# A change to a kernel

A Trainium2 kernel in raw Bass for eight cores. Each change is traced through the code before it is run; then its result is given, and at the end why.

## The inputs

From the reference program:

~~~python
kernel_name = 'mk_seq_preln_d1_jaxref_1024_ed2715'
def setup_inputs(seed: int = 0):
    np.random.seed(seed)
    _w = jnp.asarray
    def _L0_attn_setup():
        import jax, jax.numpy as jnp
        import numpy as np
        B, S, E, H = (2, 2048, 1024, 16)
        D = E // H
        key = jax.random.key(seed)
        ks = jax.random.split(key, 8)
        hidden_states = jax.random.normal(ks[0], (B, S, E), dtype=jnp.float32)
        Wq = jax.random.normal(ks[1], (E, E), dtype=jnp.float32) * 0.02
        Wk = jax.random.normal(ks[2], (E, E), dtype=jnp.float32) * 0.02
        Wv = jax.random.normal(ks[3], (E, E), dtype=jnp.float32) * 0.02
        bq = jnp.zeros((E,), jnp.float32)
        bk = jnp.zeros((E,), jnp.float32)
        bv = jnp.zeros((E,), jnp.float32)
        eye = jnp.eye(E, dtype=jnp.float32)
        Wfq = eye + jax.random.normal(ks[4], (E, E), dtype=jnp.float32) * 0.02
        Wfk = eye + jax.random.normal(ks[5], (E, E), dtype=jnp.float32) * 0.02
        bfq = jnp.zeros((E,), jnp.float32)
        bfk = jnp.zeros((E,), jnp.float32)
        return dict(hidden_states=hidden_states, Wq=Wq, bq=bq, Wk=Wk, bk=bk, Wv=Wv, bv=bv, Wfq=Wfq, bfq=bfq, Wfk=Wfk, bfk=bfk)
    _L0_attn_in = _L0_attn_setup()
    def _L0_ffn_setup():
        import jax, jax.numpy as jnp
        import numpy as np
        HIDDEN = 1024
        INNER = 4096
        def _weight_quant(w):
            scale = 1.0 / jnp.clip(jnp.mean(jnp.abs(w)), 1e-05)
            wq = jnp.clip(jnp.round(w * scale), -1.0, 1.0) / scale
            return w + jax.lax.stop_gradient(wq - w)
        def _act_quant(x):
            scale = 127.0 / jnp.clip(jnp.max(jnp.abs(x), axis=-1, keepdims=True), 1e-05)
            xq = jnp.clip(jnp.round(x * scale), -128.0, 127.0) / scale
            return x + jax.lax.stop_gradient(xq - x)
        def _bitlinear(x, w):
            return jnp.einsum('bsi,oi->bso', _act_quant(x), _weight_quant(w))
        key = jax.random.key(seed)
        k0, k1, k2, k3 = jax.random.split(key, 4)
        x = jax.random.normal(k0, (4, 2048, HIDDEN), dtype=jnp.float32)
        w_gate = jax.random.normal(k1, (INNER, HIDDEN), dtype=jnp.float32) / np.sqrt(HIDDEN)
        w_up = jax.random.normal(k2, (INNER, HIDDEN), dtype=jnp.float32) / np.sqrt(HIDDEN)
        w_down = jax.random.normal(k3, (HIDDEN, INNER), dtype=jnp.float32) / np.sqrt(INNER)
        return {'x': x, 'w_gate': w_gate, 'w_up': w_up, 'w_down': w_down}
    _L0_ffn_in = _L0_ffn_setup()
    _d = {
        "L0_attn_hidden_states": _L0_attn_in["hidden_states"],
        "L0_attn_Wq": _L0_attn_in["Wq"],
        "L0_attn_bq": _L0_attn_in["bq"],
        "L0_attn_Wk": _L0_attn_in["Wk"],
        "L0_attn_bk": _L0_attn_in["bk"],
        "L0_attn_Wv": _L0_attn_in["Wv"],
        "L0_attn_bv": _L0_attn_in["bv"],
        "L0_attn_Wfq": _L0_attn_in["Wfq"],
        "L0_attn_bfq": _L0_attn_in["bfq"],
        "L0_attn_Wfk": _L0_attn_in["Wfk"],
        "L0_attn_bfk": _L0_attn_in["bfk"],
        "L0_ffn_w_gate": _L0_ffn_in["w_gate"],
        "L0_ffn_w_up": _L0_ffn_in["w_up"],
        "L0_ffn_w_down": _L0_ffn_in["w_down"],
    }
    _x0 = _d["L0_attn_hidden_states"]
    _d["L0_attn_hidden_states"] = jax.random.normal(jax.random.fold_in(jax.random.key(seed), 1), (4, 4096, 1024), dtype=_x0.dtype)
    del _x0
    return _d
~~~

## The kernel

This version passes the check below. Parts that the changes do not touch are left out, as marked.

~~~python
import numpy as np
import ml_dtypes
import concourse.bass as bass
import concourse.mybir as mybir
from concourse.bass_utils import run_bass_kernel_spmd
from contextlib import ExitStack
F32 = mybir.dt.float32
F16 = mybir.dt.float16
BF16 = mybir.dt.bfloat16
I32 = mybir.dt.int32
F8 = mybir.dt.float8e4
AX = mybir.AxisListType.X
ALU = mybir.AluOpType
ACTF = mybir.ActivationFunctionType
bfd = ml_dtypes.bfloat16
D = 1024
CH = D // 128
DI = 4096
NPAIR = 8
PSTR = 130
EPS = 1e-5
TQ = 16
TKV = 32
NQ = TQ * 128
ROUND32 = 12582912.0
ROUND16 = 1536.0
DEFER = 5
NE = 8
NWST = 4
NWF = 3
NP1 = 10
NRET = 3
NPRE = 3
LAG = 3
NXF = 6
PAIR0 = 2
NPT = 3
FIRST_D = (4, 4)
class Token:
    def __init__(self, name):
        self.name = name
        self.sem = None
        self.val = None
class Program:
    COUNT = {"tensor": "cPE", "vector": "cDV", "scalar": "cAC",
             "gpsimd": "cGP"}
    def __init__(self):
        self.lists = {"tensor": [], "vector": [], "scalar": [], "sync": [],
                      "gpsimd": []}
        self.tokens = {}
        self.count = {}
    def at(self, *name):
        if name not in self.tokens:
            self.tokens[name] = Token(name)
        return self.tokens[name]
    def put(self, eng, fn, after=(), done=None, sem=None):
        by = 16 if sem else 1
        sem = sem or (self.COUNT[eng] if done else None)
        if sem:
            self.count[sem] = self.count.get(sem, 0) + by
        if done:
            tok = self.at(*done)
            assert tok.val is None, done
            tok.sem, tok.val = sem, self.count[sem]
        self.lists[eng].append((fn, tuple(a for a in after if a), sem, by))
    def run(self, eng, e, sems):
        seen = {}
        for fn, after, sem, by in self.lists[eng]:
# ... lines 69 to 82 left out
def build_nc():
    nc = bass.Bass("TRN2", target_bir_lowering=False,
                   dynamic_dma_scratch_size=1024)
    P = Program()
    at = P.at
    def ext(name, shape, dt=F32):
        return nc.dram_tensor(name, shape, dt, kind="ExternalInput")
# ... lines 90 to 96 left out
    y_out = nc.dram_tensor("y", [NQ, D], F32, kind="ExternalOutput")
    s_eq = nc.dram_tensor("s_eq", [TQ * D, 128], BF16, kind="Internal")
    s_hq = nc.dram_tensor("s_hq", [2 * DI, 128], BF16, kind="Internal")
    top = [1152]
    def region(size):
        top[0] += size
        assert top[0] <= 229344, top[0]
        return top[0] - size
    def sb(name, n, dt, off):
        return nc.alloc_sbuf_tensor_at(name, [128, n], dt, offset=off)
# ... lines 107 to 114 left out
    identb = sb("identb", 128, BF16, rSM)
# ... lines 116 to 151 left out
    hqs = sb("hqs", DI, BF16, rLG)
# ... lines 153 to 157 left out
    NEQ = len(eqs)
# ... lines 159 to 180 left out
    def hqT_at(t, c):
        if t % 3 < 2:
            b = (hqTa, hqTb)[t % 3]
        else:
            b, c = (hqTc, hqTd)[c // 16], c % 16
        return b, c * 128
    def hqT_half(t, k):
        b, o = hqT_at(t, 16 * k)
        return b[:, o:o + 2048]
    def wd_q(r, c):
        return wd8[:, r * 16 * D:(r + 1) * 16 * D].rearrange(
            "p (j i) -> p j i", i=D)[:, :, 512 * c:512 * c + 512]
    def wsum(k):
        return wsm[:, k * 8192:(k + 1) * 8192].rearrange(
            "p (j i) -> p j i", i=512)
    MORD = (3, 5, 4, 2, 1, 7, 6)
    M_L = {1: (0, 0), 2: (1, 0), 3: (0, 0), 4: (1, 1), 5: (0, 1), 6: (1, 0),
           7: (0, 1)}
    M_R = {1: wsum(0), 2: wd_q(0, 0), 3: wsum(1), 4: wsum(2), 5: wd_q(1, 1),
           6: wd_q(0, 1), 7: wd_q(1, 0)}
    M_W = {1: ("ws", 0, 7), 2: None, 3: ("ws", 1, 7), 4: ("ws", 2, 7),
           5: None, 6: ("ws", 3, 7), 7: ("ws", 4, 7)}
    M_E = {1: 3, 2: 2, 3: None, 4: None, 5: 1, 6: 5, 7: 4}
    M_C = {1: [(0, 0, 1), (1, 1, 1)], 2: [(1, 0, 1), (1, 1, -1)],
           3: [(0, 1, 1), (1, 1, 1)], 4: [(0, 0, 1), (1, 0, 1)],
           5: [(0, 0, -1), (0, 1, 1)], 6: [(1, 1, 1)], 7: [(0, 0, 1)]}
    M_LAST = {}
# ... lines 208 to 210 left out
    def y_done(t, h):
        if t < 2 * PAIR0:
            return at("y", t, h)
        return at("yp", t // 2, M_LAST[t % 2, h], t % 2, h)
    def hqT_free(t):
        if t < 2 * PAIR0:
            return at("down", t, 1)
        return at("M", t // 2, MORD[-1])
    def down_at(t):
        if t == TQ:
            return [("P", TQ // 2 - 1, MORD)]
        if t < 2 * PAIR0 + 2:
            return [("D", k) for k in
                    {4: (1,), 5: (2, 3)}.get(t, ())]
        p = t // 2 - 1
        n = 4 if t < TQ - 2 else 2
        return [("P", p, MORD[n:] if t % 2 else MORD[:n])]
    def xf(t, a=0, b=D):
        s = t % NXF
        r = xr if s < 4 else xr2
        s = s % 4
        return r[:, s * D + a:s * D + b]
    def xT_of(i):
        return xTs[i if i < NE else (i - NE) % 5]
    def vraw(i):
        return vra[:, i * D:(i + 1) * D] if i < 4 else vrb[i - 4][...]
    sems = {}
    st = ExitStack()
    ps = st.enter_context(nc.psum_tensor("ps", [128, 4096], F32))
    AB = [ps[:, 0:1024], ps[:, 1024:2048]]
    G = [ps[:, 0:512], ps[:, 512:1024]]
    U = [ps[:, 1024:1536], ps[:, 1536:2048]]
    T = ps[:, 2048:2560]
    Tb, Th = T.bitcast(BF16), T.bitcast(F16)
    KB = [ps[:, 2560:3072], ps[:, 3072:3584], ps[:, 3584:4096]]
    def pe(fn, after=(), done=None):
        P.put("tensor", fn, after, done)
    def dv(fn, after=(), done=None):
        P.put("vector", fn, after, done)
    def ac(fn, after=(), done=None):
        P.put("scalar", fn, after, done)
    def gp(fn, after=(), done=None):
        P.put("gpsimd", fn, after, done)
    def sp(sem, out, in_, after=(), done=None):
        P.put("sync", lambda e: e.dma_start(out, in_), after, done, sem)
    def spt(sem, out, in_, after=(), done=None):
        P.put("sync", lambda e: e.dma_start(out, in_, transpose=True), after,
              done, sem)
    def acd(sem, out, in_, after=(), done=None):
        P.put("scalar", lambda e: e.dma_start(out, in_), after, done, sem)
    chunks = []
    wnat3 = wnat[...].rearrange("p (j d) -> p j d", d=D)
    def rows(name, j, dst):
        return (name, j, w_in[name].ap()[j * 128:(j + 1) * 128, :],
                lambda s: s, dst[:, j * D:(j + 1) * D])
    def block(b, h):
        return ("wk", 2 * b + h,
                w_in["wk"].ap()[h * 512:(h + 1) * 512,
                                b * 256:(b + 1) * 256]
                .rearrange("(j p) c -> p j c", p=128),
                lambda s: s.rearrange("p (j c) -> p j c", c=256),
                wnat3[:, 4 * h:4 * h + 4, b * 256:(b + 1) * 256])
    chunks += [rows("wvT", j, wv) for j in range(CH)]
    chunks += [rows("wfkT", j, wfT) for j in range(CH)]
    chunks += [block(b, h) for b in range(4) for h in range(2)]
    for j in range(CH):
        chunks += [rows("wq", j, wnat), rows("wfqT", j, wfT)]
    NV = 24
    chunk_id = {(c[0], c[1]): n for n, c in enumerate(chunks)}
    def cast_of(name, j):
        return at("cast", chunk_id[name, j])
    def slot_of(n):
        return stage[:, (n % 8) * D:(n % 8 + 1) * D]
    def load_chunk(n):
        name, j, src, view, _ = chunks[n]
        sp(f"dS{n % 8}", view(slot_of(n)), src,
           [at("cast", n - 8) if n >= 8 else None], ("chunk", n))
    def on_dve(n):
        return n >= 8 and (n % 2 == 0 if n < NV else n % 4 != 3)
    def cast_chunk(n, engs="va"):
        name, j, _, view, o_ = chunks[n]
        if ("v" if on_dve(n) else "a") not in engs:
            return
        i_ = view(slot_of(n))
        after = [at("chunk", n)]
        if n >= NV:
            after.append(at("BK"))
        if on_dve(n):
            dv(lambda e: e.tensor_copy(o_, i_), after, ("cast", n))
        else:
            ac(lambda e: e.activation(o_, i_, ACTF.Copy, bias=0.0, scale=1.0),
               after, ("cast", n))
    WI = [wg_in, wu_in, wd_in]
    def unit_src(w, u):
        if w < 2:
            c, h = u // 2, u % 2
            return WI[w].ap()[c * 128:(c + 1) * 128, h * 2048:(h + 1) * 2048]
        return wd_in.ap()[u * 256:(u + 1) * 256, :].rearrange(
            "(c p) i -> p c i", p=128)
    def unit_dst(w, u):
        return (wg8, wu8, wd8)[w][:, u * 2048:(u + 1) * 2048]
    kept = list(range(16 - NRET, 16))
    rest = list(range(16 - NRET))
    units = [(1, 1, u) for u in rest + kept] + [(1, 0, u) for u in rest]
    units += [(2, 1, u) for u in kept] + [(1, 0, u) for u in kept]
    own = [(2, 1, u) for u in rest] + [(2, 0, u) for u in kept + rest]
    for u in range(NP1):
        own[4 * u + 3:4 * u + 3] = [(1, 2, u)]
    units += own
    NA = len(units)
    units += [(1, 2, u) for u in range(NP1, 16)]
    units += [(2, 2, u) for u in kept + rest]
    unit_id = {k: n for n, k in enumerate(units)}
    cq_slot = {5 + m: m for m in range(9)}
    slot_len = [4 + (4 if i >= NE else 0) +
                (4 if i in cq_slot or TQ <= i < TKV - DEFER else 0)
                for i in range(TKV - 2)]
    slot_units = {i: [] for i in range(TKV)}
    for n in range(NPRE, NA):
        want = sum(slot_len[:4]) + (n + 1 - NPRE) * sum(slot_len[4:]) / (
            NA - NPRE)
        slot_units[next(i for i in range(TKV - 2) if sum(
            slot_len[:i + 1]) >= want - 1e-6)].append(n)
    unit_slot = {n: i for i, l in slot_units.items() for n in l}
    wslot_of, k = [], 0
    for n, (ps_, w, u) in enumerate(units):
        if w < 2 and u in kept:
            wslot_of.append(None)
# ... lines 339 to 343 left out
    before = {}
    for n, s in enumerate(wslot_of):
# ... lines 346 to 348 left out
        before[n] = at("unit", earlier[-1]) if earlier else None
    last_x = max(m for m in range(len(units)) if wslot_of[m] == NWST - 1)
    def wslot(n):
        s = wslot_of[n]
        if s is None:
            k = units[n][2] - 16 + NRET
            return keep[units[n][1]][:, k * 2048:(k + 1) * 2048]
        return wst[:, s * 2048:(s + 1) * 2048]
    ready = {0: [at("CQ", 8)], 1: [at("cast", len(chunks) - 1),
                                   at("cast", len(chunks) - 2)]}
    def unit_load(n, put=None):
        ps_, w, u = units[n]
        dst = wslot(n)
        if w == 2:
            dst = dst.rearrange("p (c i) -> p c i", i=D)
        if w == 2 and ps_ == 2 and u in kept:
            return
        if wslot_of[n] is None:
            if ps_ == 1:
                (put or sp)(f"dR{w}{u}", dst, unit_src(w, u), ready[w], ("wld", n))
            return
        (put or sp)(f"dW{wslot_of[n]}", dst, unit_src(w, u), [before[n]],
                    ("wld", n))
    def unit_gp(n):
        ps_, w, u = units[n]
        if ps_ == 2:
            b = wslot(n)
            gp(lambda e: e.tensor_scalar(
                b, b, msum[:, 4 + w:5 + w], ROUND32, op0=ALU.mult,
                op1=ALU.add),
                [at("unit", unit_id[1, w, u]) if u in kept else
                 at("wld", n), at("scale", w)], ("usc", n))
# ... lines 381 to 404 left out
    def mean_dv1(w):
        dv(lambda e: e.reduce_sum(msum[:, w:w + 1],
                                  absc[:, 16 * w:16 * w + 16], axis=AX),
           [at("unit", unit_id[1, w, 15])], ("msum", w))
    def mean_pe(w, tfree):
        pe(lambda e: e.matmul(T[:, 0:1], ones[...], msum[:, w:w + 1],
                              start=True, stop=True),
           [at("msum", w), tfree], ("MN", w))
    def mean_dv2(w):
        dv(lambda e: e.tensor_scalar(
            msum[:, 12 + w:13 + w], T[:, 0:1], 1.0 / (D * DI), EPS,
            op0=ALU.mult, op1=ALU.max), [at("MN", w)], ("mean", w))
        dv(lambda e: e.reciprocal(msum[:, 4 + w:5 + w],
                                  msum[:, 12 + w:13 + w]),
           [at("mean", w)], ("scale", w))
        f = 1.0 / 127.0 if w < 2 else 1.0
        dv(lambda e: e.tensor_scalar(
            msum[:, 8 + w:9 + w], msum[:, 12 + w:13 + w], f, None,
            op0=ALU.mult), [at("mean", w)], ("deq", w))
# ... lines 424 to 431 left out
    def xsrc(i):
        t, src = (i, x_oth) if i < TQ else (i - TQ, x_own)
        return src.ap()[t * 128:(t + 1) * 128, :]
# ... lines 435 to 438 left out
    item_bank = {}
    def item(key, lhs, rhs, after, done, freed, bank=None):
        b = item_no[0] % 2 if bank is None else bank
        item_no[0] += 1
# ... lines 443 to 453 left out
    def w_rhs(w):
        return lambda c, h: w[:, c * D + 512 * h:c * D + 512 * h + 512]
    def x_lhs(i):
        x = xT_of(i)
        return lambda c: x[:, c * 128:c * 128 + 128]
    def bank4(i):
        return ps[:, 1024 * i:1024 * i + 512].bitcast(BF16)
    def pe_xt4(i):
        for c in range(CH):
            pe(lambda e, c=c: e.transpose(
                bank4(i)[:, c * 128:(c + 1) * 128],
                xh[:, c * 128:(c + 1) * 128], identb[...]),
               [at("XH", i), at("ids")] if c == 0 else (),
               ("XT", i) if c == CH - 1 else None)
    def pe_v4(i, j):
        for h in range(2):
            pe(lambda e, h=h: e.matmul(
                ps[:, 1024 * i + 512 * h:1024 * i + 512 * h + 512],
                xT_of(i)[:, j * 128:j * 128 + 128],
                wv[:, j * D + 512 * h:j * D + 512 * h + 512],
                start=(j == 0), stop=(j == CH - 1)),
               [at("XTe", i), cast_of("wvT", j)] if h == 0 else (),
               ("V", i) if h == 1 and j == CH - 1 else None)
# ... lines 477 to 486 left out
    def brep_lhs(k):
        return lambda c: brep[:, k * D + c * 128:k * D + c * 128 + 128]
    t_free = [at("VR", 2)]
    def pe_xt(i):
        for c in range(CH):
            pe(lambda e, c=c: e.transpose(
                Tb[:, c * 128:(c + 1) * 128], xh[:, c * 128:(c + 1) * 128],
                identb[...]),
               [at("XH", i), at("ids"), t_free[0]] if c == 0 else (),
               ("XT", i) if c == CH - 1 else None)
        t_free[0] = at("XTe", i)
    def pe_kv(i):
        s = i % 2
        for pr in range(NPAIR):
            o = KB[pr // 3][:, PSTR * (pr % 3):PSTR * (pr % 3) + 129]
            pe(lambda e, pr=pr, o=o: e.matmul(
                o, ek[:, s * D + pr * 128:s * D + pr * 128 + 128],
                vst[:, s * 1040 + pr * PSTR:s * 1040 + pr * PSTR + 129],
                start=(i == 0 and pr % 3 == 0),
                stop=(i == TKV - 1 and pr in (2, 5, 7))),
               [at("VC", i), at("VR", 2), at("VR", 3)] if pr == 0 else (),
               ("KV", i) if pr == NPAIR - 1 else None)
    def pe_k(i):
        item(("K", i), x_lhs(i), w_rhs(wck),
             [at("XTe", i), at("CKe", 7), at("CKe", 6)], ("K", i),
             at("TK", i))
    def pe_v(i):
        item(("V", i), x_lhs(i), w_rhs(wv),
             [at("XTe", i)], ("V", i), at("VR" if i < NE else "VC", i))
    def pe_q(t, bank=None):
        item(("Q", t), x_lhs(TQ + t), w_rhs(wcq), [at("CQe", 7)], ("Q", t),
             at("TQ", t), bank)
    def pe_cq(m):
        if m < 8:
            item(("CQ", m), lambda c: wnat[:, c * D + m * 128:
                                           c * D + m * 128 + 128],
                 w_rhs(wfT), [cast_of("wq", 7), cast_of("wfqT", 7)],
                 ("CQ", m), at("CQe", m))
        else:
            item(("CQ", 8), brep_lhs(1), w_rhs(wfT), [at("brep", 1)],
                 ("CQ", 8), at("CQe", 8))
# ... lines 528 to 542 left out
    for i in range(TKV):
# ... lines 544 to 551 left out
        if i in mean_at:
            mean_pe(mean_at[i], t_free[0])
            t_free[0] = at("mean", mean_at[i])
        if i == TKV - 1:
            pe_q(late_q[0])
# ... lines 557 to 564 left out
    pe_q(late_q[1])
    def pe_ctx(t, part, bank, free):
        prs = range(3 * part, min(3 * part + 3, NPAIR))
        for k, pr in enumerate(prs):
            pe(lambda e, k=k, pr=pr: e.matmul(
                bank[:, PSTR * k:PSTR * k + PSTR],
                eld[t % 2][:, pr * 128:pr * 128 + 128],
                kvs[:, pr * PSTR:pr * PSTR + PSTR],
                start=(k == 0), stop=(pr in (2, 5, 7))),
               [at("eld", t), at("kvs", 0), at("kvs", 2), free]
               if k == 0 else (),
               ("ctx", t, part) if pr in (2, 5, 7) else None)
    def pe_at(t):
        for c in range(CH):
            pe(lambda e, c=c: e.transpose(
                Th[:, c * 128:(c + 1) * 128], aq16[:, c * 128:(c + 1) * 128],
                identh[...]),
               [at("aq16", t), t_free[0]] if c == 0 else (),
               ("AT", t) if c == CH - 1 else None)
        t_free[0] = at("aqT", t)
    def pe_down(t, h):
        for c in range(32):
            b, o = hqT_at(t, c)
            pe(lambda e, c=c, b=b, o=o: e.matmul(
                KB[1 + h], b[:, o:o + 128],
                wd8[:, c * D + 512 * h:c * D + 512 * h + 512],
                start=(c == 0), stop=(c == 31)),
               [at("hqT", t, c // 16), at("unit", unit_id[2, 2, c // 2]),
                at("y", t - 1, h) if t else at("cm", LAG + 1, 1 + h)],
               ("down", t, h) if c == 31 else None)
    m_free = [at("y", 2 * PAIR0 - 1, 0), at("y", 2 * PAIR0 - 1, 1)]
    m_bank, m_no = {}, [0]
    def pe_m(p, m):
        k = m_no[0] % 2
        m_no[0] += 1
        m_bank[p, m] = KB[1 + k]
        a, r = M_L[m]
        l_ = hqT_half(2 * p + a, r)
        ts = (2 * p, 2 * p + 1) if m in (4, 2, 1, 7, 6) else (2 * p,)
        after = [m_free[k]] + [at("hqT", t, h) for t in ts for h in range(2)]
        after.append(at(*M_W[m]) if p == PAIR0 and M_W[m] else None)
        after.append(at("e", p, M_E[m], 1) if M_E[m] else None)
        for c in range(16):
            pe(lambda e, c=c: e.matmul(
                KB[1 + k], l_[:, c * 128:c * 128 + 128], M_R[m][:, c, :],
                start=(c == 0), stop=(c == 15)),
               after if c == 0 else (), ("M", p, m) if c == 15 else None)
        a, h, _ = M_C[m][-1]
        m_free[k] = at("yp", p, m, a, h)
    def pe_downs(t):
        for d in down_at(t):
            if d[0] == "D":
                pe_down(d[1], 0)
                pe_down(d[1], 1)
            else:
                for m in d[2]:
                    pe_m(d[1], m)
    for p in range(3):
        pe_ctx(0, p, KB[p], None)
    pe_q(late_q[2])
    pe_q(late_q[3], 0)
    pe_q(late_q[4], 1)
    pe_at(0)
    gfree = {0: [at("TQ", late_q[3])], 1: [at("TQ", late_q[3])]}
    ufree = {0: [at("TQ", late_q[4])], 1: [at("TQ", late_q[4])]}
    def hqe(t, g):
        return ("hqT", t, g // 2) if g % 2 else ("hqe", t, g)
    def pe_hqt(t, g):
        for c in range(CH):
            o = g * D + c * 128
            pe(lambda e, c=c, o=o: e.transpose(
                Tb[:, c * 128:(c + 1) * 128], hqs[:, o:o + 128], identb[...]),
               [at("hq", t, g), t_free[0]] if c == 0 else (),
               ("HT", t, g) if c == CH - 1 else None)
        t_free[0] = at(*hqe(t, g))
    def pe_half(t, oc, out, w8, after, done):
        a = aqT[:, (t % 2) * D:(t % 2 + 1) * D]
        for c in range(CH):
            pe(lambda e, c=c: e.matmul(
                out, a[:, c * 128:c * 128 + 128],
                w8[:, c * DI + 512 * oc:c * DI + 512 * oc + 512],
                start=(c == 0), stop=(c == CH - 1)),
               after if c == 0 else (), done if c == CH - 1 else None)
    WL = max(unit_id[2, w, u] for w in range(2) for u in range(16))
    def ctx_bank(t, part):
        return KB[part] if t <= LAG + 1 else (KB[0], T, KB[0])[part]
    for t in range(TQ):
        if 0 < t <= LAG:
            for k in range(3):
                pe_ctx(t + 1, k, KB[k], at("cm", t, 2) if k == 0 else None)
        for oc in range(8):
            b = oc % 2
            pe_half(t, oc, G[b], wg8,
                    gfree[b] + [at("aqT", t), at("unit", WL)], ("G", t, oc))
            pe_half(t, oc, U[b], wu8, ufree[b], ("U", t, oc))
            gfree[b], ufree[b] = [at("silu", t, oc)], [at("h", t, oc)]
            if t == 1 and oc == 1:
                mean_pe(2, t_free[0])
                t_free[0] = at("mean", 2)
            if oc == 0 and (t == 0 or LAG < t < TQ - 1):
                pe_ctx(t + 1, 0, KB[0], at("cm", t, 2))
                if t == 0:
                    pe_ctx(t + 1, 1, KB[1], None)
                    pe_ctx(t + 1, 2, KB[2], None)
                else:
                    pe_ctx(t + 1, 1, T, t_free[0])
                    t_free[0] = at("cm", t + 1, 1)
            if LAG < t < TQ - 1 and oc == 1:
                pe_ctx(t + 1, 2, KB[0], at("cm", t + 1, 0))
            if 0 < t <= NPT and 2 <= oc < 6:
                pe_hqt(t - 1, oc - 2)
            if t + 1 < TQ and oc == 6:
                pe_at(t + 1)
            if (t, oc) == FIRST_D:
                pe_down(0, 0)
                pe_down(0, 1)
        pe_downs(t)
    pe_downs(TQ)
    def load_x(i):
        s = i % 4
        sp(f"dX{s}", xr[:, s * D:(s + 1) * D], xsrc(i),
           [at("XH", i - 4) if i >= 4 else None], ("x", i))
    def load_bias(n, dst, done, after=()):
        sp("dC" + n, dst[...], b_in[n].ap().rearrange("(a d) -> a d", a=1)
           .broadcast_to([128, D]), after, done)
    sp("dC0", identb[...], id_b.ap())
    sp("dC0", identh[...], id_h.ap(), (), ("ids",))
    load_x(0)
    load_x(1)
    load_chunk(0)
    load_chunk(1)
    load_x(2)
    load_chunk(2)
    load_chunk(3)
    load_x(3)
    for n in range(4, 8):
        load_chunk(n)
    for i in range(4, NE):
        load_x(i)
    sp("dC2", b8[:, 0:CH], bk8.ap())
    sp("dC2", b8[:, CH:2 * CH], bq8.ap(), (), ("b8",))
    for n in range(8, NV):
        load_chunk(n)
    load_bias("bfk", bkc, ("bfk",))
    for n in range(4):
        unit_load(n)
    for n in range(NV, NV + 8):
        load_chunk(n)
    unit_load(4)
    def load_xf(t):
        if t < 4:
            free = at("XH", TKV - 4 + t)
        elif t < NXF:
            free = at("unit", last_x)
        else:
            free = at("yst", t - NXF)
        s = t % NXF
        sp(f"dX{s}" if s < 4 else f"dF{s}", xf(t), xsrc(TQ + t), [free],
           ("x2in", t))
    for i in range(TKV):
        if i < 2:
            for n in range(NV + 8 + 4 * i, NV + 12 + 4 * i):
                load_chunk(n)
        if i == NE:
            load_bias("bfq", bqc, ("bfq",), [at("VE", 7)])
            load_bias("bv", bvb, ("biases",), [at("VE", 5)])
        if 4 <= i < TKV - 4:
            load_x(i + 4)
        elif i >= TKV - 4:
            load_xf(i + 4 - TKV)
        for n in slot_units[i]:
            if n > 4 and wslot_of[n] is not None:
                unit_load(n)
    def load_eld(t):
        free = (at("ctx", t - 2, 2) if t >= 2 else
                (at("KV", TKV - 1) if t == 1 else None))
        spt(f"dL{t % 2}", eld[t % 2][...], s_eq.ap()[t * D:(t + 1) * D, :],
            [at("eqs", t), free], ("eld", t))
    def store_y(t):
        sp(f"dY{t % NXF}", y_out.ap()[t * 128:(t + 1) * 128, :], xf(t),
           [y_done(t, 0), y_done(t, 1)], ("yst", t))
    def hq_out(t):
        for h in range(2):
            move_hq(t, h)
    def hq_back(t):
        for h in range(2):
            load_hq(t, h)
    def move_hq(t, h):
        r = s_hq.ap()[(t % 2) * DI + 2048 * h:(t % 2) * DI + 2048 * h + 2048, :]
        sp(f"dH{h}", r.rearrange("(c n) k -> n c k", n=128),
           hqs[:, 2048 * h:2048 * h + 2048].rearrange(
               "p (c k) -> p c k", k=128),
           [at("hq", t, 2 * h), at("hq", t, 2 * h + 1),
            at("hqT", t - 2, h) if t >= 2 else None], ("hst", t, h))
    def load_hq(t, h):
        r = s_hq.ap()[(t % 2) * DI + 2048 * h:(t % 2) * DI + 2048 * h + 2048, :]
        b, o = hqT_at(t, 16 * h)
        spt(f"dG{h}", b[:, o:o + 2048], r,
            [at("hst", t, h), hqT_free(t - 3) if t >= 3 else None,
             at("Q", TQ - 1), at("EQ", TQ - 2)] +
            [at("eqs", TQ - 1 - k) for k in range(NEQ)], ("hqT", t, h))
# ... lines 766 to 771 left out
    for t in range(TQ):
        if t + 2 < TQ:
            load_eld(t + 2)
        if t > NPT:
            hq_out(t - 1)
            hq_back(t - 1)
        if t > LAG:
            store_y(t - 1 - LAG)
        if NXF <= t + 2 < TQ:
            load_xf(t + 2)
# ... lines 782 to 785 left out
    P.put("sync", lambda e: e.nop(),
          [at("yst", t) for t in range(TQ - NXF, TQ)])
    def dv_stats(i):
        s = i % 4
        x = xr[:, s * D:(s + 1) * D]
        for h in range(2):
            dv(lambda e, h=h: e.bn_stats(
                bnst[:, s * 12 + 6 * h:s * 12 + 6 * h + 6],
                x[:, 512 * h:512 * h + 512]), [at("x", i)], ("bn", i, h))
        dv(lambda e: e.bn_aggr(mv[:, 2 * s:2 * s + 2],
                               bnst[:, s * 12:s * 12 + 12]),
           [at("bn", i, 0), at("bn", i, 1)], ("mv", i))
    def ac_r(i):
        s = i % 4
        ac(lambda e: e.activation(
            lnv[:, s:s + 1], mv[:, 2 * s + 1:2 * s + 2], ACTF.Ln,
            bias=cst[:, 0:1], scale=1.0), [at("mv", i), at("memset")],
           ("lnv", i))
        ac(lambda e: e.activation(
            rr[:, s:s + 1], lnv[:, s:s + 1], ACTF.Exp, bias=0.0,
            scale=-0.5), [at("lnv", i)], ("r", i))
    def dv_xh(i):
        s = i % 4
        dv(lambda e: e.tensor_scalar(
            xh[...], xr[:, s * D:(s + 1) * D], mv[:, 2 * s:2 * s + 1],
            rr[:, s:s + 1], op0=ALU.subtract, op1=ALU.mult),
           [at("r", i), at("XT", i - 1) if i else None], ("XH", i))
    def dv_xte(i):
        b = bank4(i) if i < 4 else Tb
        dv(lambda e: e.tensor_copy(xT_of(i)[...], b),
           [at("XT", i)], ("XTe", i))
    def dv_logits(key, o, bias, after, done):
        b = AB[item_bank[key]]
        dv(lambda e: e.tensor_tensor(o, b, bias[...], op=ALU.add),
           after, done)
    def dv_max(o, col, after, done):
        dv(lambda e: e.reduce_max(nm[:, col:col + 1], o, axis=AX,
                                  negate=True), after, done)
    def dv_tk(i):
        o = lg[:, 0:D]
        dv_logits(("K", i), o, bkc,
                  [at("K", i), at("BKe"), at("EK", i - 1) if i else None],
                  ("TK", i))
        dv_max(o, i % 2, [at("TK", i)], ("MK", i))
# ... lines 830 to 836 left out
    def dv_tq(t):
        o, free = lq_at[t]
        dv_logits(("Q", t), o, bqc, [at("Q", t), at("CQe", 8)] + free,
                  ("TQ", t))
    def dv_mq(t):
        dv_max(lq_at[t][0], 2 + t % 6,
               [at("TQ", t), at("EQ", t - 6) if t >= 6 else None],
               ("MQ", t))
    def dv_rz(i):
        s = i % 2
        dv(lambda e: e.reciprocal(rz[:, s:s + 1], zk[:, s:s + 1]),
           [at("EK", i)], ("rz", i))
    def dv_cqe(m):
        b = AB[item_bank[("CQ", m)]]
        if m < 8:
            dv(lambda e: e.tensor_copy(wcq[:, m * D:(m + 1) * D], b),
               [at("CQ", m), at("VE", m // 2)], ("CQe", m))
        else:
            dv(lambda e: e.tensor_tensor(bqc[...], bqc[...], b, op=ALU.add),
               [at("CQ", m), at("bfq")], ("CQe", m))
    def dv_brep(k):
        dv(lambda e: e.tensor_copy(
            brep[:, k * D:(k + 1) * D].rearrange("p (c m) -> p c m", m=128),
            b8[:, k * CH:(k + 1) * CH].rearrange("p (c m) -> p c m", m=1)
            .broadcast_to([128, CH, 128])), [at("b8")], ("brep", k))
    def evac(put, o, i_, after, done):
        if put == "v":
            dv(lambda e: e.tensor_copy(o, i_), after, done)
        else:
            ac(lambda e: e.activation(o, i_, ACTF.Copy, bias=0.0, scale=1.0),
               after, done)
    def v_raw(i):
        b = (ps[:, 1024 * i:1024 * i + 1024] if i < 4 else
             AB[item_bank[("V", i)]])
        evac("v" if i == 2 else "a", vraw(i), b, [at("V", i)], ("VR", i))
    def cke(m):
        evac("v" if m % 2 == 0 else "a", wck[:, m * D:(m + 1) * D],
             AB[item_bank[("CK", m)]], [at("CK", m)], ("CKe", m))
    def dv_in(i):
        dv_stats(i)
        ac_r(i)
        dv_xh(i)
    dv(lambda e: e.memset(ones[...], 1.0), (), ("ones",))
    dv(lambda e: e.memset(cst[:, 0:1], EPS))
    dv(lambda e: e.memset(cst[:, 1:2], -ROUND32))
    dv(lambda e: e.memset(kvs[...], 0.0), (), ("memset",))
    for i in range(2):
        dv_stats(i)
        ac_r(i)
    cast_chunk(0)
    cast_chunk(1)
    dv_xh(0)
    dv_xte(0)
    dv_xh(1)
    dv_stats(2)
    ac_r(2)
    cast_chunk(2)
    cast_chunk(3)
    dv_xte(1)
    dv_xh(2)
    dv_xte(2)
    dv_stats(3)
    ac_r(3)
    for n in range(4, 8):
        cast_chunk(n)
    dv_xh(3)
    dv_xte(3)
    for i in (4, 5):
        dv_stats(i)
        ac_r(i)
    dv_xh(4)
    for i in range(3):
        v_raw(i)
    dv_xte(4)
    v_raw(3)
    dv_xh(5)
    for i in range(5, NE):
        if i + 1 < NE:
            dv_stats(i + 1)
            ac_r(i + 1)
        dv_xte(i)
        if i + 1 < NE:
            dv_xh(i + 1)
        cast_chunk(2 * i - 2)
        cast_chunk(2 * i - 1)
# ... lines 922 to 953 left out
    for i in range(TKV):
        dv_rz(i)
        if NE <= i + 2 < TKV:
            dv_xh(i + 2)
        if i < 4:
            for n in range(NV + 4 * i, NV + 4 * i + 4):
                if n not in (NV, NV + 1, NV + 2, NV + 4):
                    cast_chunk(n, "v")
        if NE <= i + 3 < TKV:
            dv_stats(i + 3)
        if i in mean_at:
            mean_dv1(mean_at[i])
# ... lines 966 to 975 left out
    dv_tq(late_q[0])
    def kvs_evac(put, name):
        banks = (0,) if name == 0 else (1, 2)
        for b in banks:
# ... lines 980 to 993 left out
    dv_tq(late_q[1])
    def dv_ctx(t, part, bank):
        npr = 3 if part < 2 else 2
        r = rden[:, 6 * part:6 * part + 2 * npr]
# ... lines 998 to 1031 left out
    def dv_ln2a(t):
        x2 = xf(t)
        xall = [at("x2", t, p) for p in range(3)]
        for h in range(2):
            dv(lambda e, h=h: e.bn_stats(
                bn2[:, 6 * h:6 * h + 6], x2[:, 512 * h:512 * h + 512]),
               xall, ("bn2", t, h))
        dv(lambda e: e.bn_aggr(mv2[...], bn2[...]),
           [at("bn2", t, 0), at("bn2", t, 1)], ("mv2", t))
        dv(lambda e: e.tensor_scalar(
            tmp[...], x2, mv2[:, 0:1], None, op0=ALU.subtract),
           [at("mv2", t), at("aq16", t - 1) if t else None], ("xc", t))
    def dv_ln2b(t):
        if t:
            s = 8 * (t % 2)
            rsqrt(l2[:, s:s + 1], t)
# ... lines 1048 to 1066 left out
    def ac_aq(t):
        s = 8 * (t % 2)
        ac(lambda e: e.activation(
            aq16[...], tmp[...], ACTF.Copy, bias=ROUND16,
            scale=l2[:, s + 4:s + 5]),
           [at("f2", t), at("AT", t - 1) if t else None], ("aq16", t))
    def dv_aqt(t):
        s = t % 2
        dv(lambda e: e.tensor_scalar(
            aqT[:, s * D:(s + 1) * D], Th, -ROUND16, None, op0=ALU.add),
           [at("AT", t)], ("aqT", t))
# ... lines 1078 to 1089 left out
    def dv_dsc(t):
        d = 8 * (t % 4)
        dv(lambda e: e.tensor_scalar(
            hsc[:, d + 3:d + 4], hsc[:, d + 1:d + 2], msum[:, 10:11],
            None, op0=ALU.mult), [at("hc", t), at("deq", 2)],
           ("dsc", t))
        dv(lambda e: e.tensor_scalar(
            hsc[:, d + 4:d + 5], hsc[:, d + 1:d + 2], msum[:, 10:11],
            -1.0, op0=ALU.mult, op1=ALU.mult), [at("hc", t), at("deq", 2)],
           ("ndsc", t))
    def dv_yp(p, m):
        for a, h, sg in M_C[m]:
            t = 2 * p + a
            x2 = xf(t, 512 * h, 512 * h + 512)
            k = 8 * (t % 4) + (3 if sg > 0 else 4)
            dv(lambda e, x2=x2, k=k: e.scalar_tensor_tensor(
                x2, m_bank[p, m], hsc[:, k:k + 1], x2, op0=ALU.mult,
                op1=ALU.add),
               [at("M", p, m), at("dsc", t), at("ndsc", t), y_prev.get((t, h))],
               ("yp", p, m, a, h))
            y_prev[t, h] = at("yp", p, m, a, h)
    y_prev = {}
    def dv_e(p, k):
        a, b = 2 * p, 2 * p + 1
        o, i, op, after = {
            1: ((a, 1), (a, 0), ALU.add, []),
            2: ((b, 0), (b, 1), ALU.add, []),
            3: ((a, 0), (b, 1), ALU.add, [at("M", p, 3)]),
            4: ((a, 1), (a, 0), ALU.subtract, [at("M", p, 5)]),
            5: ((b, 0), (a, 0), ALU.subtract, [at("M", p, 2)])}[k]
        after = after + [at("hqT", t, h) for t in {o[0], i[0]}
                         for h in range(2)]
        after += {3: [at("e", p, 1, 1)], 4: [at("e", p, 3, 1)],
                  5: [at("e", p, 3, 1), at("e", p, 2, 1)]}.get(k, [])
        for n in range(2):
            o_ = hqT_half(*o)[:, D * n:D * n + D]
            i_ = hqT_half(*i)[:, D * n:D * n + D]
            dv(lambda e, o_=o_, i_=i_: e.tensor_tensor(o_, o_, i_, op=op),
               after, ("e", p, k, n))
    def w_sum(put, k, j):
        o, x, y, op = [
            (wsum(0), wd_q(0, 0), wd_q(1, 1), ALU.add),
            (wsum(1), wd_q(0, 1), wd_q(1, 1), ALU.subtract),
            (wsum(2), wd_q(1, 0), wd_q(0, 0), ALU.subtract),
            (wd_q(0, 1), wd_q(0, 1), wd_q(0, 0), ALU.add),
            (wd_q(1, 0), wd_q(1, 0), wd_q(1, 1), ALU.add)][k]
        sl = slice(2 * j, 2 * j + 2)
        after = [at("unit", len(units) - 1)]
        if k > 2:
            after += [at("down", 2 * PAIR0 - 1, 1),
                      at("ws", (1, 2)[k - 3], 7)]
        put(lambda e: e.tensor_tensor(o[:, sl, :], x[:, sl, :], y[:, sl, :],
                                      op=op, saturate=False), after,
            ("ws", k, j))
# ... lines 1144 to 1160 left out
                    dv_e(p, 3)
                if m == 5:
                    dv_e(p, 4)
                if m == 2:
                    dv_e(p, 5)
    def dv_y(t, h):
        x2 = xf(t, 512 * h, 512 * h + 512)
        if h == 0:
            dv_dsc(t)
        dv(lambda e: e.scalar_tensor_tensor(
            x2, KB[1 + h], hsc[:, 8 * (t % 4) + 3:8 * (t % 4) + 4], x2,
            op0=ALU.mult, op1=ALU.add),
           [at("down", t, h), at("dsc", t)], ("y", t, h))
    def dv_hqe(t, g):
        b, o = hqT_at(t, 8 * g)
        dv(lambda e: e.tensor_copy(b[:, o:o + D], Tb),
           [at("HT", t, g), at("Q", TQ - 1), at("EQ", TQ - 2)] +
           [at("eqs", TQ - 1 - k) for k in range(NEQ)], hqe(t, g))
    def dv_h(t, oc):
        s, s2, k = 8 * (t % 2), 4 * (t % 2), oc // 2
        sl = silu[:, (oc % 2) * 512:(oc % 2) * 512 + 512]
        dv(lambda e: e.scalar_tensor_tensor(
            hmid[:, 512 * oc:512 * oc + 512], U[oc % 2], l2[:, s + 6:s + 7],
            sl, op0=ALU.mult, op1=ALU.mult),
           [at("U", t, oc), at("silu", t, oc), at("sgu", t, 1),
            at("hq", t - 1, k) if t else
            (at("EQ", late_q[2 * k - 2]) if k > 1 else None)],
           ("h", t, oc))
        if oc % 2:
            dv(lambda e: e.tensor_reduce(
                hmx[:, s2 + k:s2 + k + 1], hmid[:, D * k:D * k + D],
                axis=AX, op=ALU.max, apply_absolute_value=True),
               [at("h", t, oc), at("h", t, oc - 1)], ("hmx", t, k))
    def dv_hscale(t):
        s, s2 = 8 * (t % 4), 4 * (t % 2)
        dv(lambda e: e.tensor_reduce(hsc[:, s:s + 1], hmx[:, s2:s2 + 4],
                                     axis=AX, op=ALU.max),
           [at("hmx", t, 3)], ("hm", t))
        dv(lambda e: e.tensor_scalar(
            hsc[:, s + 1:s + 2], hsc[:, s:s + 1], EPS, 1.0 / 127.0,
            op0=ALU.max, op1=ALU.mult), [at("hm", t)], ("hc", t))
        dv(lambda e: e.reciprocal(hsc[:, s + 2:s + 3], hsc[:, s + 1:s + 2]),
           [at("hc", t)], ("hs", t))
    ws_dve = {(7, j): [(3, j)] for j in range(8)}
    ws_down = {1: [(1, j) for j in range(8)], 2: [(2, j) for j in range(4)],
               3: [(2, j) for j in range(4, 8)]}
    for t in range(TQ):
        if t == 1:
            mean_dv1(2)
        if 0 < t <= LAG:
            for k in range(3):
                dv_ctx(t + 1, k, ctx_bank(t + 1, k))
        for oc in range(8):
            dv_h(t, oc)
            if 0 < t <= NPT and 2 <= oc < 6:
                dv_hqe(t - 1, oc - 2)
            if t == 1 and oc == 1:
                mean_dv2(2)
            if t + 1 < TQ:
                if oc == 0 and not 0 < t <= LAG:
                    dv_ctx(t + 1, 0, ctx_bank(t + 1, 0))
                    dv_ctx(t + 1, 1, ctx_bank(t + 1, 1))
                if oc == 1 and not 0 < t <= LAG:
                    dv_ctx(t + 1, 2, ctx_bank(t + 1, 2))
                if oc == 2:
# ... lines 1226 to 1234 left out
            if (t, oc) == FIRST_D:
                dv_y(0, 0)
                dv_y(0, 1)
            for k, j in ws_dve.get((t, oc), ()):
                w_sum(dv, k, j)
        dv_hscale(t)
# ... lines 1241 to 1244 left out
    def ac_ek(i):
        ac(lambda e: e.activation(
            ek[:, (i % 2) * D:(i % 2 + 1) * D], lg[:, 0:D], ACTF.Exp,
            bias=nm[:, i % 2:i % 2 + 1], scale=1.0,
            accum_out=zk[:, i % 2:i % 2 + 1]),
           [at("MK", i), at("KV", i - 2) if i >= 2 else None], ("EK", i))
    def ac_ve(i):
        s = i % 2
        b = vraw(i) if i < NE else AB[item_bank[("V", i)]]
        ac(lambda e: e.activation(
            vst[:, s * 1040:(s + 1) * 1040]
            .rearrange("p (c k) -> p c k", k=PSTR)[:, :, 0:128],
            b.rearrange("p (c k) -> p c k", k=128), ACTF.Copy, bias=0.0,
            scale=rz[:, s:s + 1]),
           [at("VR" if i < NE else "V", i), at("rz", i),
            at("KV", i - 2) if i >= 2 else None],
           ("VE", i))
        ac(lambda e: e.activation(
            vst[:, s * 1040:(s + 1) * 1040]
            .rearrange("p (c k) -> p c k", k=PSTR)[:, :, 128:129],
            rz[:, s:s + 1].rearrange("p (c k) -> p c k", c=1)
            .broadcast_to([128, NPAIR, 1]), ACTF.Copy, bias=0.0, scale=1.0),
           (), ("VC", i))
    def ac_eq(t):
        k = t % NEQ
        ac(lambda e: e.activation(
            eqs[k][...], lq_at[t][0], ACTF.Exp,
            bias=nm[:, 2 + t % 6:3 + t % 6], scale=1.0),
           [at("MQ", t), at("eqs", t - NEQ) if t >= NEQ else at("CQ", 8)],
           ("EQ", t))
        acd(f"dE{k}", s_eq.ap()[t * D:(t + 1) * D, :].rearrange(
            "(c n) k -> n c k", n=128),
            eqs[k][...].rearrange("p (c k) -> p c k", k=128),
            [at("EQ", t)], ("eqs", t))
    ac_ek(0)
    ac_ek(1)
    for i in range(TKV):
        us = slot_units[i]
        ac_ve(i)
        for w in (1, 0):
            if i == (14, 4)[w]:
                for u in kept:
                    unit_load(unit_id[1, w, u], acd)
        if i < 4:
            for n in range(NV + 4 * i, NV + 4 * i + 4):
                if n not in (NV, NV + 1, NV + 2, NV + 4):
                    cast_chunk(n, "a")
        for n in us[0:1]:
            unit_ac(n)
        if NE <= i + 3 < TKV:
            ac_r(i + 3)
        if i in slot_q:
            ac_eq(slot_q[i])
        for n in us[1:]:
            unit_ac(n)
        if 0 < i < TKV - 1:
# ... lines 1301 to 1313 left out
    def ac_silu(t, oc):
        s = 8 * (t % 2)
        ac(lambda e: e.activation(
            silu[:, (oc % 2) * 512:(oc % 2) * 512 + 512], G[oc % 2],
            ACTF.Silu, bias=0.0, scale=l2[:, s + 5:s + 6]),
           [at("G", t, oc), at("sgu", t, 0),
            at("h", t, oc - 2) if oc >= 2 else
            at("h", t - 1, oc + 6) if t else
            (at("eqs", late_q[0]) if oc else at("Q", late_q[2]))],
           ("silu", t, oc))
    def ac_hq(t, g):
        ac(lambda e: e.activation(
            hqs[:, g * D:(g + 1) * D], hmid[:, g * D:(g + 1) * D],
            ACTF.Copy, bias=-ROUND32, scale=1.0),
           [at("hr", t, g)] + ([at("HT", t - 1, g) if t <= NPT else
                                at("hst", t - 1, g // 2)] if t else
                               [at("EQ", TQ - 4), at("EQ", TQ - 2)]),
           ("hq", t, g))
    for t in range(TQ):
        us = ffn_units.get(t, {})
        early = 0 < t <= LAG + 1
        for oc in range(8):
            if early and oc < 2:
# ... lines 1337 to 1343 left out
            if oc in us:
                unit_ac(us[oc])
                if us[oc] + NWF < len(units):
                    unit_load(us[oc] + NWF, acd)
        if t > LAG:
            for g in range(4):
                ac_hq(t, g)
    def gp_xb(t):
        gp(lambda e: e.tensor_tensor(xf(t), xf(t), bvb[...], op=ALU.add),
           [at("x2in", t), at("biases")], ("xb", t))
    def gp_hr(t, g):
        o = hmid[:, g * D:(g + 1) * D]
        k = 8 * (t % 4) + 2
        gp(lambda e: e.tensor_scalar(
            o, o, hsc[:, k:k + 1], ROUND32, op0=ALU.mult, op1=ALU.add),
           [at("hs", t)], ("hr", t, g))
    for i in range(TKV):
        for n in slot_units[i]:
            unit_gp(n)
    gp_xb(0)
    gp_xb(1)
    ws_pool = {5: [(0, j) for j in range(8)], 6: [(4, j) for j in range(8)]}
    for t in range(TQ):
        if t:
            for g in range(4):
                gp_hr(t - 1, g)
        if t + 2 < TQ and t != FIRST_D[0]:
            gp_xb(t + 2)
        for n in ffn_units.get(t, {}).values():
            unit_gp(n)
        if t == FIRST_D[0]:
            gp_xb(t + 2)
        for k, j in ws_pool.get(t, ()):
            w_sum(gp, k, j)
    for g in range(4):
        gp_hr(TQ - 1, g)
    names = sorted(P.count)
    for n in names:
        sems[n] = st.enter_context(nc.semaphore(n))
    with nc.Block() as blk:
        blk.tensor(lambda e: P.run("tensor", e, sems))
        blk.vector(lambda e: P.run("vector", e, sems))
        blk.scalar(lambda e: P.run("scalar", e, sems))
        blk.gpsimd(lambda e: P.run("gpsimd", e, sems))
        blk.sync(lambda e: P.run("sync", e, sems))
    st.close()
    return nc
def _layouts(inputs):
    def f32(n):
        return np.asarray(inputs[n], np.float32)
    hs = f32("L0_attn_hidden_states")
    B, S, _ = hs.shape
# ... lines 1396 to 1421 left out
def kernel(**inputs):
    nc = build_nc()
    res = run_bass_kernel_spmd(nc, _layouts(inputs), core_ids=list(range(8)))
    B, S, E = inputs["L0_attn_hidden_states"].shape
    out = np.empty((B, S, E), np.float32)
    half = S // 2
    for c in range(2 * B):
        b, h = c // 2, c % 2
        out[b, h * half:(h + 1) * half] = res.results[c]["y"]
    return out
~~~

## The check

Each version is built for the chip and then run in the instruction-level simulator with its race detector on. The run must end, and the outputs must be finite and agree with the reference within bounds. A version can fail by a data race, a semaphore race, a deadlock, NaN or inf, wrong values, a read of memory that it has not written, or a refusal by the build. The simulator fills memory that was never written with NaN and refuses most reads of bytes that still belong to an earlier tile.

## Change 1, to the kernel above

~~~diff
--- before.py
+++ after.py
@@ -281,9 +281,9 @@
         return at("cast", chunk_id[name, j])
     def slot_of(n):
         return stage[:, (n % 8) * D:(n % 8 + 1) * D]
-    def load_chunk(n):
+    def load_chunk(n, put=None):
         name, j, src, view, _ = chunks[n]
-        sp(f"dS{n % 8}", view(slot_of(n)), src,
+        (put or sp)(f"dS{n % 8}", view(slot_of(n)), src,
            [at("cast", n - 8) if n >= 8 else None], ("chunk", n))
     def on_dve(n):
         return n >= 8 and (n % 2 == 0 if n < NV else n % 4 != 3)
@@ -590,7 +590,7 @@
                 wd8[:, c * D + 512 * h:c * D + 512 * h + 512],
                 start=(c == 0), stop=(c == 31)),
                [at("hqT", t, c // 16), at("unit", unit_id[2, 2, c // 2]),
-                at("y", t - 1, h) if t else at("cm", LAG + 1, 1 + h)],
+                at("y", t - 1, h) if t else at(*hqe(NPT - 1, 2 + h))],
                ("down", t, h) if c == 31 else None)
     m_free = [at("y", 2 * PAIR0 - 1, 0), at("y", 2 * PAIR0 - 1, 1)]
     m_bank, m_no = {}, [0]
@@ -630,13 +630,15 @@
     def hqe(t, g):
         return ("hqT", t, g // 2) if g % 2 else ("hqe", t, g)
     def pe_hqt(t, g):
+        bank = KB[1 + g % 2].bitcast(BF16)
         for c in range(CH):
             o = g * D + c * 128
             pe(lambda e, c=c, o=o: e.transpose(
-                Tb[:, c * 128:(c + 1) * 128], hqs[:, o:o + 128], identb[...]),
-               [at("hq", t, g), t_free[0]] if c == 0 else (),
+                bank[:, c * 128:(c + 1) * 128], hqs[:, o:o + 128],
+                identb[...]),
+               [at("hq", t, g), at(*hqe(t, g - 2)) if g > 1 else
+                at("cm", t + 2, 1 + g)] if c == 0 else (),
                ("HT", t, g) if c == CH - 1 else None)
-        t_free[0] = at(*hqe(t, g))
     def pe_half(t, oc, out, w8, after, done):
         a = aqT[:, (t % 2) * D:(t % 2 + 1) * D]
         for c in range(CH):
@@ -651,7 +653,8 @@
     for t in range(TQ):
         if 0 < t <= LAG:
             for k in range(3):
-                pe_ctx(t + 1, k, KB[k], at("cm", t, 2) if k == 0 else None)
+                pe_ctx(t + 1, k, KB[k], at("cm", t, 2) if k == 0 else
+                       at(*hqe(t - 2, 1 + k)) if t > 1 else None)
         for oc in range(8):
             b = oc % 2
             pe_half(t, oc, G[b], wg8,
@@ -687,15 +690,13 @@
     def load_bias(n, dst, done, after=()):
         sp("dC" + n, dst[...], b_in[n].ap().rearrange("(a d) -> a d", a=1)
            .broadcast_to([128, D]), after, done)
+    for n in range(4):
+        load_chunk(n, acd)
+    load_x(0)
     sp("dC0", identb[...], id_b.ap())
     sp("dC0", identh[...], id_h.ap(), (), ("ids",))
-    load_x(0)
     load_x(1)
-    load_chunk(0)
-    load_chunk(1)
     load_x(2)
-    load_chunk(2)
-    load_chunk(3)
     load_x(3)
     for n in range(4, 8):
         load_chunk(n)
@@ -880,12 +881,13 @@
     dv(lambda e: e.memset(cst[:, 0:1], EPS))
     dv(lambda e: e.memset(cst[:, 1:2], -ROUND32))
     dv(lambda e: e.memset(kvs[...], 0.0), (), ("memset",))
-    for i in range(2):
-        dv_stats(i)
-        ac_r(i)
+    dv_stats(0)
+    ac_r(0)
+    dv_xh(0)
+    dv_stats(1)
+    ac_r(1)
     cast_chunk(0)
     cast_chunk(1)
-    dv_xh(0)
     dv_xte(0)
     dv_xh(1)
     dv_stats(2)
@@ -1173,7 +1175,8 @@
            [at("down", t, h), at("dsc", t)], ("y", t, h))
     def dv_hqe(t, g):
         b, o = hqT_at(t, 8 * g)
-        dv(lambda e: e.tensor_copy(b[:, o:o + D], Tb),
+        bank = KB[1 + g % 2].bitcast(BF16)
+        dv(lambda e: e.tensor_copy(b[:, o:o + D], bank),
            [at("HT", t, g), at("Q", TQ - 1), at("EQ", TQ - 2)] +
            [at("eqs", TQ - 1 - k) for k in range(NEQ)], hqe(t, g))
     def dv_h(t, oc):
@@ -1201,7 +1204,7 @@
             op0=ALU.max, op1=ALU.mult), [at("hm", t)], ("hc", t))
         dv(lambda e: e.reciprocal(hsc[:, s + 2:s + 3], hsc[:, s + 1:s + 2]),
            [at("hc", t)], ("hs", t))
-    ws_dve = {(7, j): [(3, j)] for j in range(8)}
+    ws_dve = {(6 + k, j): [(3 + k, j)] for k in range(2) for j in range(8)}
     ws_down = {1: [(1, j) for j in range(8)], 2: [(2, j) for j in range(4)],
                3: [(2, j) for j in range(4, 8)]}
     for t in range(TQ):
@@ -1282,7 +1285,7 @@
         us = slot_units[i]
         ac_ve(i)
         for w in (1, 0):
-            if i == (14, 4)[w]:
+            if i == (14, 7)[w]:
                 for u in kept:
                     unit_load(unit_id[1, w, u], acd)
         if i < 4:
@@ -1362,7 +1365,7 @@
             unit_gp(n)
     gp_xb(0)
     gp_xb(1)
-    ws_pool = {5: [(0, j) for j in range(8)], 6: [(4, j) for j in range(8)]}
+    ws_pool = {5: [(0, j) for j in range(8)]}
     for t in range(TQ):
         if t:
             for g in range(4):
~~~

### Trace

1. The diff, in order.
- `load_chunk` takes `put`; the semaphore `dS{n%8}` keeps its name.
- `pe_down(0,h)` waits `hqe(NPT-1, 2+h)` in place of `cm(LAG+1, 1+h)`.
- `pe_hqt` writes KB[1+g%2] as BF16, not T, and no longer updates `t_free`.
- `pe_ctx(t+1,k)` for t in 1..3 gets waits for k=1,2.
- Chunks 0..3 go through `acd`; `load_x(0)` precedes the identity loads.
- `dv_xh(0)` precedes `dv_stats(1)`.
- `dv_hqe` reads KB[1+g%2].
- `ws_dve` holds k=3 at t=6 and k=4 at t=7; `ws_pool` loses k=4.
- Kept w=1 units load at i=7, not 4.

2. Chunk loads. The load section runs before any printed `ac(...)` call is executed, so the scalar list starts with four DMAs without waits. Could `dS0` be met by the wrong increment? Chunk 0 takes value 16 (scalar) and chunk 8 takes 32 (sync). Chunk 8 waits `at("cast", 0)`, and cast 0 waits `("chunk", 0)`. The two DMAs are therefore never in flight together, although they sit on different queues. Chunks 1..3 behave alike. `acd` has the same argument order as `sp`. `identb` and `identh` still share `dC0`, and `ids` stands at the full 32, so swapping with `load_x(0)` changes no value.

3. First LayerNorm. The vector list is memsets, stats(0), xh(0), stats(1). `XH 0` waits `r 0`, which the scalar engine makes from `mv 0` and `memset`, both ahead in the vector list. The scalar list reads four DMAs, lnv0, r0, lnv1, r1, cast 0, cast 1: no loop. `dv_xh(1)` still waits `XT 0` before rewriting `xh`.

4. Transpose operand. KB[1] is `ps[:, 3072:3584]`, 512 fp32 words, which is 1024 BF16 columns; eight 128-column transposes fill 0..1023 in one bank, as T did. KB[2] is columns 3584:4096. Output dtype and unit step are as before, so pairs stay aligned.

5. Banks at loop t=1. PE runs ctx(2,0..2) into KB[0..2], with k=0 waiting `cm(1,2)`. Are KB[1] and KB[2] free? Their last contents were ctx(1,1) and ctx(1,2). `cm(1,2)` is the last part's release, and PE queue order puts k=1,2 behind k=0's wait. `dv_ctx` is partly left out; the printed waits use `cm` as the per-part bank release in `t_free[0] = at("cm", t + 1, 1)` and the old down wait.
Then hqt(0,0) into KB[1] waits `cm(2,1)`, hqt(0,1) into KB[2] waits `cm(2,2)`, hqt(0,2) waits `hqe(0,0)`, and hqt(0,3) waits `hqe(0,1)`, which is `("hqT",0,0)`. Each names the last reader of its own bank.

6. Loop t=2: ctx(3,1) into KB[1] waits `hqe(0,2)`, and ctx(3,2) into KB[2] waits `hqe(0,3)` = `hqT(0,1)`; those are the last readers from t=1. KB[0] holds only ctx, released by `cm(2,2)`. Loop t=3: ctx(4,1) waits `hqe(1,2)`, ctx(4,2) waits `hqe(1,3)`, then hqt(2,g) waits `cm(4,1+g)`. Loop t=4: ctx(5) uses KB[0], T, KB[0]. At (4,4) down(0,0) into KB[1] waits `hqe(2,2)`, and down(0,1) into KB[2] waits `hqe(2,3)`. With NPT=3 the last hqt is t=2, so these are the final transposes. Concurrent PE writes and vector reads fall in different banks.

7. Does a transpose disturb the written bits of ctx groups? ctx has `start=(k == 0)` and leaves k=1,2 to overwrite. By the Trainium skill's PSUM page, the first start clears the whole bank's bits in the written quadrants, so disjoint columns 130.. and 260.. find clear bits. The ctx group has closed and been read before hqt enters, and down starts with `start=(c == 0)`. No accumulation spans a transpose.

8. T without hqt. Its users are now mean_pe(2) at t=1, pe_at, and ctx part 1 from t=4. pe_at(2) waits `mean 2`, whose producer follows `aqT 1` in T's chain; pe_at(3) waits `aqT 2`; ctx(5,1) waits `aqT 4`. `t_free` always names T's last reader.

9. Cycle check. PE at t=1, oc=4 wants `hqe(0,0)`, issued by vector after `dv_h(1,2)`, which needs only U(1,2). ctx(3,2) wants `hqe(0,3)`, issued at t=1, oc=5. Both lie earlier in the vector list than anything that depends on them. `ac_hq(t,g)` still waits `HT(t-1,g)` before rewriting `hqs`; those tokens remain.

10. w_sum k=3 at t=6: q(0,1) += q(0,0), after the last unit, `down(3,1)` and `ws(1,7)`. `down_at(5)` gives D 2 and 3, so PE does down(3,1) before loop 6. At t=6 pair 2 runs M 3, 5, 4, 2, reading wsum(1), q(1,1), wsum(2), q(0,0). None reads q(0,1), and q(0,0) is only read. M 6 alone reads q(0,1) and waits `ws(3,7)`.

11. w_sum k=4 at t=7 on the vector engine: q(1,0) += q(1,1), after `ws(2,7)`. `ws_down` places k=2 with D 2 and 3. Its only M reader is M 7, in `down_at(7)` = (1,7,6), which waits `("ws",4,7)`. Can this deadlock? ws(4,7) is at (7,7), and PE reaches M(2,7) after all halves of t=7. The vector must not wait on M(2,7) earlier. `dv_downs` is partly left out, but ws(3,7) formerly sat at exactly (7,7) and gated M 6, next after M 7; nothing printed consumes M 7 earlier. The operand form is the one k=3 already uses on this engine. `ws(0,7)`, wanted by M 1, stays on the pool at t=5. Each token is defined once.

12. Kept w=1 loads. Units (1,1,13..15) are n=13,14,15. Is i=7 too late? slot_len is 4 for i 0..4, 8 for 5..7, 12 for 8..13, 8 for 14,15, 12 for 16..26, 8 for 27..29. The sum from 4 is 272; NA=35+39=74, so the step is 272/71=3.83. n=13 wants 16+11*3.83=58.1; cumulative sums are 44 at i=7, 56 at 8, 68 at 9, so slot 9. n=15 wants 65.8, also slot 9. The loads issue on the scalar queue at i=7, two slots earlier. `ready[1]` waits casts 39 and 38, both issued in slot i=3. Each kept destination has its own `dR` semaphore.

13. Weighing. No fault emerged. The riskiest new access is the transposes sharing KB[1] and KB[2] with ctx and down; `at(*hqe(t - 2, 1 + k)) if t > 1`, the `cm(t + 2, 1 + g)` wait and `hqe(NPT - 1, 2 + h)` close it. The remaining doubt is the hidden part of `dv_downs` around M 7. The forecast is a pass.

Verdict before the run: it passes the check (chance of passing: 90 in 100).

### Result

The version passed the check.

## Why change 1 passed

A near version deadlocked:

~~~text
DeadlockException: Deadlock detected!
simulate(): machine quiescent with 64 timeline(s) still parked — deadlock:
  core 0 I-133: parked on SemWait { wait: SyncWait { sync_type: semaphore, id: 100, ant_name: Some("cAC"), wait_mode: sem_ge_imm, wait_value: Some(5), wait_reg: None }, receive_overhead_ns: 29 }
~~~

From that version to this one:

~~~diff
--- before.py
+++ after.py
@@ -691,4 +691,6 @@
         sp("dC" + n, dst[...], b_in[n].ap().rearrange("(a d) -> a d", a=1)
            .broadcast_to([128, D]), after, done)
+    for n in range(4):
+        load_chunk(n, acd)
     load_x(0)
     sp("dC0", identb[...], id_b.ap())
@@ -880,6 +882,4 @@
     dv(lambda e: e.memset(cst[:, 1:2], -ROUND32))
     dv(lambda e: e.memset(kvs[...], 0.0), (), ("memset",))
-    for n in range(4):
-        load_chunk(n, acd)
     dv_stats(0)
     ac_r(0)
@@ -1381,5 +1381,4 @@
     for g in range(4):
         gp_hr(TQ - 1, g)
-    print({n: (units[n], i) for i, l in slot_units.items() for n in l if units[n][2] > 12})
     names = sorted(P.count)
     for n in names:
~~~

The easiest place to break was the move of chunks 0 to 3 to the scalar queue. `put` fixes a token's value when it is called: `self.count[sem] = self.count.get(sem, 0) + by`, then `tok.sem, tok.val = sem, self.count[sem]`. Calls that share a semaphore must therefore stand in the order in which their DMAs can complete. Here `load_chunk(n, acd)` stands before `load_x(0)`, ahead of every sync call of `load_chunk`. On `dS0` chunk 0 gets 16, and chunks 8, 16, 24 and 32 get 32, 48, 64 and 80.

The near version made the calls after the memsets, when all the sync loads were already counted. The scalar list came out the same, but on `dS0` chunk 8 got 16 and chunk 0 got 80. Cast 0 then waits for 80, while chunk 8 waits `at("cast", n - 8)`, which is cast 0. Only chunk 0's DMA can land, so `dS0` stays at 16.

The message fits: a wait for `cAC` at 5. The scalar increments are lnv 0, r 0, lnv 1, r 1, then cast 0 as the fifth. The message names its waiter only as I-133. It is likely the first V matmul, since it waits cast 0. The rule comes from the code of `put`, and the message agrees with it.

The transposes in KB[1] and KB[2] are closed by the `hqe` and `cm` waits.

On a chip. No chip run of this version is shown, and a pass in the simulator leaves that open.

The trace in hindsight. The forecast was right. Step 2 decided it: it noted that "Chunk 0 takes value 16 (scalar) and chunk 8 takes 32 (sync)" and that chunk 8 waits cast 0, the pair that the near version breaks. It did not spell out that `put` sets values by call order. Step 6 is false in "then hqt(2,g) waits cm(4,1+g)": that holds for g 0 and 1, while g 2 and 3 wait `hqe(2,0)` and `hqe(2,1)`. The conclusion stands, because those are the last readers of the same banks. Step 1 says that `pe_ctx(t+1,k)` gets waits for k=1,2 at t in 1..3, but the code gives them only for t above 1; at t=1 they are `None`, as step 5 assumes. Step 9 is false in saying that `dv_h(1,2)` needs only U(1,2): it also waits `silu(1,2)`, `sgu(1,1)` and `hq(0,1)`. None of the printed producers of these waits on an `hqe` token of tile 0, so no cycle follows from the printed code. The slot counts in step 12 recount correctly (272, 71, slot 9). Steps 5 and 11 leaned on the left-out `dv_ctx` and `dv_downs`. The pass settles both doubts for the simulator: no race on the ctx banks and no wait cycle around M 7.

To carry over. When a load moves to another queue in a builder that numbers semaphore values at call time, list every call on that semaphore in call order and check that each value can be reached before the waits that depend on it, even if no engine's list changes order.
